# Attention inner loop regrouped to four key tiles per group, with the pending-work queue and the bias-split slots of the plan rearranged

A Trainium2 kernel in Tile, reviewed for correctness before it was run.

## The reference

~~~python
import numpy as np
import jax
import jax.numpy as jnp
def _softmax(x, axis=-1):
    return jax.nn.softmax(x, axis=axis)
def _gelu(x):
    return jax.nn.gelu(x, approximate=True)
def _silu(x):
    return jax.nn.silu(x)
def _sigmoid(x):
    return jax.nn.sigmoid(x)
def _layernorm(x, axis=-1, eps=1e-5):
    m = jnp.mean(x, axis=axis, keepdims=True)
    v = jnp.var(x, axis=axis, keepdims=True)
    return (x - m) / jnp.sqrt(v + eps)
def _scatter_add(tgt, idx, src, axis=0):
    return tgt.at[idx].add(src)
def _segment_sum(src, seg, n):
    return jax.ops.segment_sum(src, seg, n)
kernel_name = 'mk_conv_preact_d2_conv_nhwc768_00b6f5'
def setup_inputs(seed: int = 0):
    np.random.seed(seed)
    _w = jnp.asarray
    def _rec_inputs():
        import jax
        import jax.numpy as jnp
        _gk = jax.random.key(seed)
        x = -0.0005963 + 1.001 * jax.random.normal(jax.random.fold_in(_gk, 1), (4, 32, 32, 768), jnp.float32)
        return x
    x = _rec_inputs()
    def _L0_conv_setup():
        import jax, jax.numpy as jnp
        import numpy as np
        B, H, W, C = (4, 32, 32, 768)
        NH = 12
        HD = C // NH
        def _get_rel_pos(q_size, k_size, rel_pos):
            q_coords = jnp.arange(q_size)[:, None] * max(k_size / q_size, 1.0)
            k_coords = jnp.arange(k_size)[None, :] * max(q_size / k_size, 1.0)
            rel = (q_coords - k_coords + (k_size - 1) * max(q_size / k_size, 1.0)).astype(jnp.int32)
            return rel_pos[rel]
        key = jax.random.key(seed)
        ks = jax.random.split(key, 12)
        s = 1.0 / np.sqrt(C)
        return {'hidden_states': jax.random.normal(ks[0], (B, H, W, C), jnp.float32), 'Wq': jax.random.normal(ks[1], (C, C), jnp.float32) * s, 'bq': jax.random.normal(ks[2], (C,), jnp.float32) * 0.02, 'Wk': jax.random.normal(ks[3], (C, C), jnp.float32) * s, 'bk': jax.random.normal(ks[4], (C,), jnp.float32) * 0.02, 'Wv': jax.random.normal(ks[5], (C, C), jnp.float32) * s, 'bv': jax.random.normal(ks[6], (C,), jnp.float32) * 0.02, 'Wp': jax.random.normal(ks[7], (C, C), jnp.float32) * s, 'bp': jax.random.normal(ks[8], (C,), jnp.float32) * 0.02, 'rel_h': jax.random.normal(ks[9], (2 * H - 1, HD), jnp.float32) * 0.02, 'rel_w': jax.random.normal(ks[10], (2 * W - 1, HD), jnp.float32) * 0.02}
    _L0_conv_all = _L0_conv_setup()
    _L0_conv_in = {k: v for k, v in _L0_conv_all.items() if k in ('Wq', 'bq', 'Wk', 'bk', 'Wv', 'bv', 'Wp', 'bp', 'rel_h', 'rel_w', )}
    del _L0_conv_all
    def _L1_conv_setup():
        import jax, jax.numpy as jnp
        import numpy as np
        NUM_HEADS = 12
        HEAD_DIM = 64
        DIM = NUM_HEADS * HEAD_DIM
        EPS = 1e-05
        def layer_norm(x, g, b):
            m = jnp.mean(x, axis=-1, keepdims=True)
            v = jnp.mean(jnp.square(x - m), axis=-1, keepdims=True)
            return (x - m) * jax.lax.rsqrt(v + EPS) * g + b
        def dwconv3x3(x, w):
            return jax.lax.conv_general_dilated(x, w, window_strides=(1, 1), padding=[(1, 1), (1, 1)], dimension_numbers=('NHWC', 'HWIO', 'NHWC'), feature_group_count=x.shape[-1])
        key = jax.random.key(seed)
        ks = jax.random.split(key, 16)
        d = {}
        d['x'] = jax.random.normal(ks[0], (1, 64, 64, DIM), jnp.float32)
        d['w_qkv'] = jax.random.normal(ks[1], (3 * DIM, DIM), jnp.float32) * 0.02
        d['b_qkv'] = jnp.zeros((3 * DIM,), jnp.float32)
        d['w_pool_q'] = jax.random.normal(ks[2], (3, 3, 1, HEAD_DIM), jnp.float32) * 0.1
        d['w_pool_k'] = jax.random.normal(ks[3], (3, 3, 1, HEAD_DIM), jnp.float32) * 0.1
        d['w_pool_v'] = jax.random.normal(ks[4], (3, 3, 1, HEAD_DIM), jnp.float32) * 0.1
        d['g_q'] = jnp.ones((HEAD_DIM,), jnp.float32)
        d['b_q'] = jnp.zeros((HEAD_DIM,), jnp.float32)
        d['g_k'] = jnp.ones((HEAD_DIM,), jnp.float32)
        d['b_k'] = jnp.zeros((HEAD_DIM,), jnp.float32)
        d['g_v'] = jnp.ones((HEAD_DIM,), jnp.float32)
        d['b_v'] = jnp.zeros((HEAD_DIM,), jnp.float32)
        d['rel_pos_h'] = jax.random.normal(ks[5], (127, HEAD_DIM), jnp.float32) * 0.02
        d['rel_pos_w'] = jax.random.normal(ks[6], (127, HEAD_DIM), jnp.float32) * 0.02
        d['w_proj'] = jax.random.normal(ks[7], (DIM, DIM), jnp.float32) * 0.02
        d['b_proj'] = jnp.zeros((DIM,), jnp.float32)
        return d
    _L1_conv_all = _L1_conv_setup()
    _L1_conv_in = {k: v for k, v in _L1_conv_all.items() if k in ('w_qkv', 'b_qkv', 'w_pool_q', 'w_pool_k', 'w_pool_v', 'g_q', 'b_q', 'g_k', 'b_k', 'g_v', 'b_v', 'rel_pos_h', 'rel_pos_w', 'w_proj', 'b_proj', )}
    del _L1_conv_all
    return {
        "x": x,
        "L0_conv_Wq": _L0_conv_in["Wq"],
        "L0_conv_bq": _L0_conv_in["bq"],
        "L0_conv_Wk": _L0_conv_in["Wk"],
        "L0_conv_bk": _L0_conv_in["bk"],
        "L0_conv_Wv": _L0_conv_in["Wv"],
        "L0_conv_bv": _L0_conv_in["bv"],
        "L0_conv_Wp": _L0_conv_in["Wp"],
        "L0_conv_bp": _L0_conv_in["bp"],
        "L0_conv_rel_h": _L0_conv_in["rel_h"],
        "L0_conv_rel_w": _L0_conv_in["rel_w"],
        "L1_conv_w_qkv": _L1_conv_in["w_qkv"],
        "L1_conv_b_qkv": _L1_conv_in["b_qkv"],
        "L1_conv_w_pool_q": _L1_conv_in["w_pool_q"],
        "L1_conv_w_pool_k": _L1_conv_in["w_pool_k"],
        "L1_conv_w_pool_v": _L1_conv_in["w_pool_v"],
        "L1_conv_g_q": _L1_conv_in["g_q"],
        "L1_conv_b_q": _L1_conv_in["b_q"],
        "L1_conv_g_k": _L1_conv_in["g_k"],
        "L1_conv_b_k": _L1_conv_in["b_k"],
        "L1_conv_g_v": _L1_conv_in["g_v"],
        "L1_conv_b_v": _L1_conv_in["b_v"],
        "L1_conv_rel_pos_h": _L1_conv_in["rel_pos_h"],
        "L1_conv_rel_pos_w": _L1_conv_in["rel_pos_w"],
        "L1_conv_w_proj": _L1_conv_in["w_proj"],
        "L1_conv_b_proj": _L1_conv_in["b_proj"],
    }
def reference(x, L0_conv_Wq, L0_conv_bq, L0_conv_Wk, L0_conv_bk, L0_conv_Wv, L0_conv_bv, L0_conv_Wp, L0_conv_bp, L0_conv_rel_h, L0_conv_rel_w, L1_conv_w_qkv, L1_conv_b_qkv, L1_conv_w_pool_q, L1_conv_w_pool_k, L1_conv_w_pool_v, L1_conv_g_q, L1_conv_b_q, L1_conv_g_k, L1_conv_b_k, L1_conv_g_v, L1_conv_b_v, L1_conv_rel_pos_h, L1_conv_rel_pos_w, L1_conv_w_proj, L1_conv_b_proj):
    import jax
    import jax.numpy as jnp
    def _L0_conv_ref(hidden_states, Wq, bq, Wk, bk, Wv, bv, Wp, bp, rel_h, rel_w):
        import jax, jax.numpy as jnp
        import numpy as np
        B, H, W, C = (4, 32, 32, 768)
        NH = 12
        HD = C // NH
        def _get_rel_pos(q_size, k_size, rel_pos):
            q_coords = jnp.arange(q_size)[:, None] * max(k_size / q_size, 1.0)
            k_coords = jnp.arange(k_size)[None, :] * max(q_size / k_size, 1.0)
            rel = (q_coords - k_coords + (k_size - 1) * max(q_size / k_size, 1.0)).astype(jnp.int32)
            return rel_pos[rel]
        b, h, w, c = hidden_states.shape
        hw = h * w
        x = hidden_states.reshape(b, hw, c)
        def heads(t):
            return t.reshape(b, hw, NH, HD).transpose(0, 2, 1, 3).reshape(b * NH, hw, HD)
        q = heads(x @ Wq + bq)
        k = heads(x @ Wk + bk)
        v = heads(x @ Wv + bv)
        attn = jnp.einsum('bqd,bkd->bqk', q, k) / np.sqrt(HD)
        Rh = _get_rel_pos(h, h, rel_h)
        Rw = _get_rel_pos(w, w, rel_w)
        rq = q.reshape(b * NH, h, w, HD)
        rel_bias_h = jnp.einsum('bhwc,hkc->bhwk', rq, Rh)
        rel_bias_w = jnp.einsum('bhwc,wkc->bhwk', rq, Rw)
        attn = (attn.reshape(b * NH, h, w, h, w) + rel_bias_h[:, :, :, :, None] + rel_bias_w[:, :, :, None, :]).reshape(b * NH, hw, hw)
        attn = jax.nn.softmax(attn, axis=-1)
        out = jnp.einsum('bqk,bkd->bqd', attn, v)
        out = out.reshape(b, NH, h, w, HD).transpose(0, 2, 3, 1, 4).reshape(b, h, w, c)
        return out @ Wp + bp
    def _L1_conv_ref(x, w_qkv, b_qkv, w_pool_q, w_pool_k, w_pool_v, g_q, b_q, g_k, b_k, g_v, b_v, rel_pos_h, rel_pos_w, w_proj, b_proj):
        import jax, jax.numpy as jnp
        import numpy as np
        NUM_HEADS = 12
        HEAD_DIM = 64
        DIM = NUM_HEADS * HEAD_DIM
        EPS = 1e-05
        def layer_norm(x, g, b):
            m = jnp.mean(x, axis=-1, keepdims=True)
            v = jnp.mean(jnp.square(x - m), axis=-1, keepdims=True)
            return (x - m) * jax.lax.rsqrt(v + EPS) * g + b
        def dwconv3x3(x, w):
            return jax.lax.conv_general_dilated(x, w, window_strides=(1, 1), padding=[(1, 1), (1, 1)], dimension_numbers=('NHWC', 'HWIO', 'NHWC'), feature_group_count=x.shape[-1])
        B, H, W, _ = x.shape
        nh, hd = (NUM_HEADS, HEAD_DIM)
        scale = hd ** (-0.5)
        qkv = x @ w_qkv.T + b_qkv
        qkv = qkv.reshape(B, H, W, 3, nh, hd).transpose(3, 0, 4, 1, 2, 5)
        qkv = qkv.reshape(3, B * nh, H, W, hd)
        q, k, v = (qkv[0], qkv[1], qkv[2])
        q = layer_norm(dwconv3x3(q, w_pool_q), g_q, b_q)
        k = layer_norm(dwconv3x3(k, w_pool_k), g_k, b_k)
        v = layer_norm(dwconv3x3(v, w_pool_v), g_v, b_v)
        ori_q = q
        qf = q.reshape(B * nh, H * W, hd)
        kf = k.reshape(B * nh, H * W, hd)
        vf = v.reshape(B * nh, H * W, hd)
        attn = jnp.einsum('bqc,bkc->bqk', qf * scale, kf)
        coords = jnp.arange(H)
        rel_idx = coords[:, None] - coords[None, :] + (H - 1)
        Rh = rel_pos_h[rel_idx]
        Rw = rel_pos_w[rel_idx]
        r_q = qf.reshape(B * nh, H, W, hd)
        rel_h = jnp.einsum('bhwc,hkc->bhwk', r_q, Rh)
        rel_w = jnp.einsum('bhwc,wkc->bhwk', r_q, Rw)
        attn = attn.reshape(B * nh, H, W, H, W) + rel_h[:, :, :, :, None] + rel_w[:, :, :, None, :]
        attn = jax.nn.softmax(attn.reshape(B * nh, H * W, H * W), axis=-1)
        o = attn @ vf
        o = o.reshape(B * nh, H, W, hd) + ori_q
        o = o.reshape(B, nh, H, W, hd).transpose(0, 2, 3, 1, 4).reshape(B, H, W, nh * hd)
        return o @ w_proj.T + b_proj
    def _gn(v, G=32, eps=1e-5):
        B_, H_, W_, C_ = v.shape
        g = v.reshape(B_, H_, W_, G, C_ // G)
        m = jnp.mean(g, axis=(1, 2, 4), keepdims=True)
        s = jnp.var(g, axis=(1, 2, 4), keepdims=True)
        return ((g - m) / jnp.sqrt(s + eps)).reshape(v.shape)
    def _ln_c(v, eps=1e-6):
        m = jnp.mean(v, axis=-1, keepdims=True)
        s = jnp.var(v, axis=-1, keepdims=True)
        return (v - m) / jnp.sqrt(s + eps)
    def _ln_t(v, eps=1e-5):
        m = jnp.mean(v, axis=-1, keepdims=True)
        s = jnp.var(v, axis=-1, keepdims=True)
        return (v - m) / jnp.sqrt(s + eps)
    def _to_tokens(v):
        B_, H_, W_, C_ = v.shape
        return v.reshape(B_, H_ * W_, C_)
    def _from_tokens(t, like):
        return t.reshape(like.shape)
    x = x + _L0_conv_ref(_gn(x), L0_conv_Wq, L0_conv_bq, L0_conv_Wk, L0_conv_bk, L0_conv_Wv, L0_conv_bv, L0_conv_Wp, L0_conv_bp, L0_conv_rel_h, L0_conv_rel_w)
    x = x + _L1_conv_ref(_gn(x), L1_conv_w_qkv, L1_conv_b_qkv, L1_conv_w_pool_q, L1_conv_w_pool_k, L1_conv_w_pool_v, L1_conv_g_q, L1_conv_b_q, L1_conv_g_k, L1_conv_b_k, L1_conv_g_v, L1_conv_b_v, L1_conv_rel_pos_h, L1_conv_rel_pos_w, L1_conv_w_proj, L1_conv_b_proj)
    return x
~~~

## The kernel before

This version passed the check below.

~~~python
from contextlib import ExitStack
import numpy as np
import concourse.bass as bass
import concourse.tile as tile
from concourse import mybir
from concourse._compat import with_exitstack
F32 = mybir.dt.float32
F32R = mybir.dt.float32r
I32 = mybir.dt.int32
AF = mybir.ActivationFunctionType
ALU = mybir.AluOpType
AX = mybir.AxisListType
PSUM = bass.MemoryType.PSUM
P = 128
B = 4
S = 32
T = S * S
C = 768
NC = C // P
D = 64
HALF = T // 2
QC = 512
NKT = T // P
SCALE = D**-0.5
EPS = 1e-5
BIAS = (0, 24)
TAPS = 48
LN = 75
NSMALL = 81
IDENT, GROUP, CENTRE, HEADS, ONES = 0, P, 2 * P, 3 * P, 3 * P + 2
NCONST = 3 * P + 2 + D
LIMIT = 1e15
@with_exitstack
def two_layers(ctx: ExitStack, tc: tile.TileContext, keep, x_in, wqkv, wproj, rels, vrow, small, const, onehot, out):
    nc = tc.nc
    pool = lambda name, bufs, **kw: ctx.enter_context(tc.tile_pool(name=name, bufs=bufs, **kw))
    fixed = pool("fixed", 1)
    dram = pool("dram", 1, space=bass.MemoryType.DRAM)
    xnp = pool("xnp", 2)
    wp = pool("wp", 2)
    work = pool("work", 2)
    one = pool("one", 1)
    stat = pool("stat", 3)
    ps_s = pool("ps_s", 2, space=PSUM)
    ps_av = pool("ps_av", 1, space=PSUM)
    ps_m = pool("ps_m", 3, space=PSUM)
    def bank(name):
        return ps_m.tile([P, 512], F32, tag="bank", name=name)
    def halves(ps, a, b, start=True, stop=True):
        for lo in (0, D):
            nc.tensor.matmul(ps[lo : lo + D], a[:, lo : lo + D], b, start=start, stop=stop)
    nc.scalar.preload_act_table_set("natural_log_exp_and_others")
    E = mybir.EngineType
    ctx.enter_context(tc.manual_schedule(engines={E.PE, E.DVE, E.Activation, E.Pool}))
    cst = fixed.tile([P, NCONST], F32, tag="cst", name="cst")
    nc.sync.dma_start(cst, const)
    ident = cst[:, IDENT : IDENT + P]
    sm = fixed.tile([P, NSMALL], F32, tag="sm", name="sm")
    nc.sync.dma_start(sm, small)
    def col(c, lo=0, hi=P):
        return sm[lo:hi, c : c + 1]
    def rsqrt(v, n, name):
        ln = stat.tile([P, n], F32, tag=f"ln{n}", name=f"ln_{name}")
        nc.scalar.activation(ln, v, AF.Ln)
        r = stat.tile([P, n], F32, tag=f"r{n}", name=f"r_{name}")
        nc.scalar.activation(r, ln, AF.Exp, scale=-0.5)
        t = stat.tile([P, n], F32, tag=f"t{n}", name=f"t_{name}")
        nc.vector.tensor_mul(t, r, r)
        nc.vector.tensor_mul(t, t, v)
        nc.vector.tensor_scalar(t, t, -0.5, 1.5, ALU.mult, ALU.add)
        nc.vector.tensor_mul(r, r, t)
        return r
    stages = [(b0 + k, layer) for b0 in range(0, B, 2) for layer in range(2) for k in range(2)]
    items = [(b, layer, hp) for b, layer in stages for hp in range(NC)]
    mid = [dram.tile([C, T], F32, tag=f"mid{b}", name=f"mid{b}") for b in range(B)]
    def rows(x):
        return x.rearrange("(p n) t -> p n t", n=NC)
    xns = {}
    weights = {}
    uses = [(i, s) for i in range(len(items)) for s in range(3)]
    uses.sort(key=lambda u: (u[0] - 1) * 16 + ((0, 5, 11), (-8, -4, 2))[items[u[0]][1]][u[1]])
    def load_xn(stage):
        b, layer = stage
        xn = xnp.tile([P, NC, T], F32, tag="xn", name="xn")
        src = rows(mid[b] if layer else x_in[b])
        for n in range(NC):
            nc.sync.dma_start(xn[:, n, :], src[:, n, :])
        xns[stage] = xn
    def load_weights(n):
        if n >= len(uses):
            return
        i, s = uses[n]
        _, layer, hp = items[i]
        if layer == 0 and s == 2:
            bv = wp.tile([P, P], F32, tag="bv", name="bv")
            nc.sync.dma_start(bv, vrow[:, hp * P : (hp + 1) * P].to_broadcast([P, P]))
            weights[i, "bv"] = bv
        w = wp.tile([P, NC, P], F32, tag="wqkv", name="wqkv_t", bufs=3)
        nc.sync.dma_start(w, wqkv[layer, hp, :, s])
        weights[i, s] = w
    def group_norm(stage):
        xn = xns[stage]
        st = stat.tile([P, NC * 2, 6], F32, tag="bn", name="bn", bufs=1)
        for n in range(NC):
            for h in range(2):
                nc.vector.bn_stats(st[:, 2 * n + h, :], xn[:, n, h * HALF : (h + 1) * HALF])
            if n in (1, 3):
                yield
        mv = stat.tile([P, 2], F32, tag="mv", name="mv")
        nc.vector.bn_aggr(mv, st.rearrange("p a b -> p (a b)"))
        yield
        group = cst[:, GROUP : GROUP + P]
        ps = bank("gn_mean")
        nc.tensor.matmul(ps[:, 0:1], group, mv[:, 0:1], start=True, stop=True)
        mean = stat.tile([P, 1], F32, tag="gmean", name="gmean")
        nc.vector.tensor_copy(mean, ps[:, 0:1])
        d = stat.tile([P, 1], F32, tag="gd", name="gd")
        nc.vector.tensor_sub(d, mv[:, 0:1], mean)
        nc.vector.scalar_tensor_tensor(d, d, d, mv[:, 1:2], ALU.mult, ALU.add)
        yield
        ps = bank("gn_var")
        nc.tensor.matmul(ps[:, 0:1], group, d, start=True, stop=True)
        v = stat.tile([P, 1], F32, tag="gv", name="gv")
        nc.vector.tensor_scalar(v, ps[:, 0:1], EPS, None, ALU.add)
        yield
        r = rsqrt(v, 1, "gn")
        yield
        for n in range(NC):
            nc.vector.tensor_scalar(xn[:, n, :], xn[:, n, :], mean, r, ALU.subtract, ALU.mult)
            if n % 2:
                yield
    load_xn(stages[0])
    rel = fixed.tile([P, 4, 2 * S - 1], F32, tag="rel", name="rel")
    for j in range(2):
        nc.sync.dma_start(rel[j * D : (j + 1) * D], rels.rearrange("t d r -> d t r"))
    sk = fixed.tile([P, NSMALL], F32, tag="sk", name="sk")
    nc.vector.tensor_scalar(sk, sm, SCALE, None, ALU.mult)
    pbias = fixed.tile([P, NC], F32, tag="pbias", name="pbias")
    ones = fixed.tile([P, T], F32R, tag="ones", name="ones")
    plain = one.tile([P, T], F32, tag="whole", name="plain")
    for j in range(2):
        nc.sync.dma_start(plain[j * D : (j + 1) * D, :], onehot)
    nc.scalar.copy(ones, plain)
    pads = []
    for i in range(2):
        pad = fixed.tile([P, S + 2, S + 2], F32, tag=f"pad{i}", name=f"pad{i}")
        nc.gpsimd.memset(pad, 0.0)
        pads.append(pad)
    seen = fixed.tile([P, 2 * len(items) * (T // QC)], F32, tag="seen", name="seen")
    n_pads = [0]
    class Pair:
        def __init__(self, i):
            self.i = i
            self.b, self.layer, self.hp = items[i]
            self.y, self.pad, self.sq, self.c = {}, {}, {}, {}
        def column(self, s):
            return BIAS[self.layer] + 6 * s + self.hp
        def product(self, s, h):
            xn, w = xns[self.b, self.layer], weights[self.i, s]
            ps = bank("qkv")
            for n in range(NC):
                halves(ps, w[:, n, :], xn[:, n, h * HALF : (h + 1) * HALF], n == 0, n == NC - 1)
            if h:
                load_weights(uses.index((self.i, s)) + 3)
            return ps
        def plain_v(self, h):
            if h == 0:
                self.vt = work.tile([P, NKT, P], F32, tag="vt", name="vt")
            xn, w = xns[self.b, self.layer], weights[self.i, 2]
            ps = bank("v")
            tiles = range(h * (NKT // 2), (h + 1) * (NKT // 2))
            for t, g in enumerate(tiles):
                for n in range(NC):
                    halves(
                        ps[:, t * P : (t + 1) * P], xn[:, n, g * P : (g + 1) * P], w[:, n, :], n == 0, n == NC - 1
                    )
            if h:
                load_weights(uses.index((self.i, 2)) + 3)
            nc.vector.tensor_tensor(
                self.vt[:, tiles.start : tiles.stop, :], ps.rearrange("p (a c) -> p a c", c=P),
                weights[self.i, "bv"].unsqueeze(1).to_broadcast([P, NKT // 2, P]), ALU.add,
            )
        def put_q(self, ps, h, scale, bias):
            cols = slice(h * HALF, (h + 1) * HALF)
            if h == 0:
                self.q = work.tile([P, T], F32, tag="q", name="q", bufs=NC + 2)
                self.q_t = one.tile([P, T], F32, tag="q_t", name="q_t")
            nc.scalar.activation(self.q[:, cols], ps, AF.Identity, bias=bias, scale=scale)
            turned = self.q_t.rearrange("p (b a) -> p a b", b=S)[:, h * (S // 2) : (h + 1) * (S // 2), :]
            nc.scalar.activation(
                turned, ps.rearrange("p (a b) -> p a b", b=S), AF.Identity, bias=bias, scale=scale
            )
        def put_k(self, ps, h, scale, bias):
            if h == 0:
                self.k = work.tile([P, T], F32, tag="k", name="k")
            nc.scalar.activation(self.k[:, h * HALF : (h + 1) * HALF], ps, AF.Identity, bias=bias, scale=scale)
        def plain(self, s, h):
            ps = self.product(s, h)
            c = self.column(s)
            if s == 0:
                self.put_q(ps, h, 1.0, col(c))
            else:
                self.put_k(ps, h, SCALE, sk[:, c : c + 1])
        def padded(self, s, h):
            if h == 0:
                self.pad[s] = pads[n_pads[0] % 2]
                n_pads[0] += 1
            ps = self.product(s, h)
            r = h * (S // 2) + 1
            nc.scalar.activation(
                self.pad[s][:, r : r + S // 2, 1 : S + 1], ps.rearrange("p (a b) -> p a b", b=S),
                AF.Identity, bias=col(self.column(s)),
            )
        def taps(self, s, lo, hi):
            if lo == 0:
                self.y[s] = work.tile([P, T], F32, tag="y", name="y")
            y3 = self.y[s].rearrange("p (a b) -> p a b", b=S)
            for t in range(lo, hi):
                window = self.pad[s][:, t // 3 : t // 3 + S, t % 3 : t % 3 + S]
                tap = col(TAPS + 9 * s + t)
                if t == 0:
                    nc.vector.tensor_scalar(y3, window, tap, None, ALU.mult)
                else:
                    nc.vector.scalar_tensor_tensor(y3, window, tap, y3, ALU.mult, ALU.add)
        def centre(self, s):
            y = self.y[s]
            self.c[s] = c = work.tile([P, T], F32, tag="c", name="c")
            self.sq[s] = sq = one.tile([P, T], F32, tag="sq", name="sq")
            for h in range(2):
                cols = slice(h * HALF, (h + 1) * HALF)
                ps = bank("ln_c")
                for t in range(NKT // 2):
                    g = h * (NKT // 2) + t
                    halves(ps[:, t * P : (t + 1) * P], y[:, g * P : (g + 1) * P], cst[:, CENTRE : CENTRE + P])
                nc.scalar.activation(sq[:, cols], ps, AF.Square)
                nc.scalar.copy(c[:, cols], ps)
        def squares(self, s):
            self.v = v = stat.tile([P, 2 * NKT], F32, tag="lnv", name="lnv")
            nc.vector.tensor_reduce(v, self.sq[s].rearrange("p (a d) -> p a d", d=D), AX.X, ALU.add)
            nc.vector.tensor_scalar(v, v, 1.0 / D, EPS, ALU.mult, ALU.add)
        def norm(self, s):
            r = rsqrt(self.v, 2 * NKT, "ln")
            c = self.c[s].rearrange("p (a d) -> p a d", d=D)
            dst = c
            if s == 2:
                self.vt = work.tile([P, NKT, P], F32, tag="vt", name="vt")
                dst = self.vt.rearrange("p t (j d) -> p (t j) d", d=D)
            nc.vector.tensor_tensor(dst, c, r.unsqueeze(2).to_broadcast([P, 2 * NKT, D]), ALU.mult)
        def back(self, s, h):
            ps = bank("ln_t")
            for t in range(NKT // 2):
                g = h * (NKT // 2) + t
                nc.tensor.transpose(ps[:, t * P : (t + 1) * P], self.c[s][:, g * P : (g + 1) * P], ident)
            g = LN + 2 * s
            if s == 0:
                self.put_q(ps, h, col(g), col(g + 1))
            else:
                self.put_k(ps, h, sk[:, g : g + 1], sk[:, g + 1 : g + 2])
        def positions(self, g):
            if g == 0:
                self.whole = one.tile([P, T], F32, tag="whole", name="whole")
            ps = bank("rel")
            for k in range(S // 2):
                at = g * (S // 2) + k
                for j in range(2):
                    rows = slice(j * D, (j + 1) * D)
                    for i, q in enumerate((self.q, self.q_t)):
                        lo = j * D + i * S
                        nc.tensor.matmul(
                            ps[lo : lo + S, k * S : (k + 1) * S],
                            rel[rows, 2 * self.layer + i, S - 1 - at : 2 * S - 1 - at],
                            q[rows, at * S : (at + 1) * S], start=True, stop=True,
                        )
            for j in range(2):
                lo = j * D
                nc.scalar.copy(self.whole[lo : lo + S, g * HALF : (g + 1) * HALF], ps[lo : lo + S, :])
                by_col = self.whole[lo + S : lo + D, :].rearrange("p (a b) -> p b a", b=S)
                nc.scalar.copy(
                    by_col[:, g * (S // 2) : (g + 1) * (S // 2), :],
                    ps[lo + S : lo + D, :].rearrange("p (b a) -> p b a", a=S),
                )
        def split(self):
            self.bias = work.tile([P, 2, T], F32R, tag="bias", name="bias")
            for h in range(2):
                cols = slice(h * HALF, (h + 1) * HALF)
                whole = self.whole[:, cols]
                high = work.tile([P, HALF], F32, tag="t", name="high", bufs=1)
                nc.vector.tensor_scalar(high.bitcast(I32), whole.bitcast(I32), -(1 << 12), None, ALU.bitwise_and)
                nc.scalar.copy(self.bias[:, 0, cols], high)
                nc.vector.tensor_tensor(self.bias[:, 1, cols], whole, high, ALU.subtract)
        def plan(self):
            Q, K, V = 0, 1, 2
            if not self.layer:
                return [
                    (0, lambda: self.plain(Q, 0)),
                    (2, lambda: self.plain(Q, 1)),
                    (4, lambda: self.positions(0)),
                    (5, lambda: self.plain(K, 0)),
                    (7, lambda: self.plain(K, 1)),
                    (8, lambda: self.positions(1)),
                    (14, lambda: self.split()),
                    (11, lambda: self.plain_v(0)),
                    (13, lambda: self.plain_v(1)),
                ]
            pieces = [
                (-8, lambda: self.padded(Q, 0)),
                (-6, lambda: self.padded(Q, 1)),
                (-4, lambda: self.padded(K, 0)),
                (-2, lambda: self.padded(K, 1)),
                (2, lambda: self.padded(V, 0)),
                (4, lambda: self.padded(V, 1)),
                (3, lambda: self.centre(Q)),
                (5, lambda: self.squares(Q)),
                (7, lambda: self.norm(Q)),
                (8, lambda: self.back(Q, 0)),
                (8, lambda: self.back(Q, 1)),
                (9, lambda: self.centre(K)),
                (10, lambda: self.positions(0)),
                (11, lambda: self.squares(K)),
                (12, lambda: self.positions(1)),
                (13, lambda: self.norm(K)),
                (13, lambda: self.centre(V)),
                (14, lambda: self.back(K, 0)),
                (14, lambda: self.back(K, 1)),
                (14, lambda: self.squares(V)),
                (14, lambda: self.split()),
                (15, lambda: self.norm(V)),
            ]
            taps = (
                (Q, -4, (2, 2, 2, 2, 1)),
                (K, 2, (2, 2, 2, 2, 1)),
                (V, 8, (2, 2, 3, 2)),
            )
            for s, r, counts in taps:
                lo = 0
                for n in counts:
                    pieces.append((r, lambda s=s, lo=lo, n=n: self.taps(s, lo, lo + n)))
                    r, lo = r + 1, lo + n
            return pieces
    late = []
    rest, found = [], ()
    def attend(pair, os):
        q, k, bias = pair.q, pair.k, pair.bias
        os.append(q)
        nonlocal late, found
        new = []
        for c in range(T // QC):
            cols = slice(c * QC, (c + 1) * QC)
            av = ps_av.tile([P, QC], F32, tag="av", name="av")
            acc = work.tile([P, 2, QC], F32, tag="acc", name="acc", bufs=1)
            def weigh(kt, e, av=av):
                for j in range(2):
                    nc.tensor.matmul(
                        av[j * D : (j + 1) * D, :], pair.vt[:, kt, j * D : (j + 1) * D], e[:, j, :],
                        start=(kt == 0), stop=(kt == NKT - 1),
                    )
            def add(kt, e, before, acc=acc):
                if kt:
                    nc.vector.tensor_tensor(acc, before if kt == 1 else acc, e, ALU.add)
            def copy(av=av):
                weighed = one.tile([P, QC], F32, tag="weighed", name="weighed")
                nc.scalar.copy(weighed, av)
                return (weighed,)
            def sums(weighed, acc=acc):
                z = bank("z")
                for j in range(2):
                    nc.tensor.matmul(
                        z[j * D : (j + 1) * D, :], cst[:, ONES : ONES + D], acc[:, j, :],
                        start=True, stop=True,
                    )
                t = work.tile([P, QC], F32, tag="t", name="t", bufs=1)
                nc.vector.tensor_scalar(t, z, 1e18, 1e-18, ALU.min, ALU.max)
                return weighed, t
            def inverse(weighed, t, c=c):
                at = 2 * (pair.i * (T // QC) + c)
                inv = work.tile([P, QC], F32, tag="inv", name="inv", bufs=1)
                nc.scalar.activation(inv, t, AF.Copy, accum_out=seen[:, at : at + 1])
                nc.scalar.activation(inv, t, AF.Ln)
                nc.scalar.activation(inv, inv, AF.Exp, scale=-1.0, accum_out=seen[:, at + 1 : at + 2])
                return weighed, t, inv
            def result(weighed, t, inv, cols=cols):
                nc.vector.scalar_tensor_tensor(t, t, -1.0, inv, ALU.mult, ALU.mult)
                nc.vector.scalar_tensor_tensor(inv, t, 2.0, inv, ALU.add, ALU.mult)
                if pair.layer:
                    nc.vector.tensor_tensor(inv, weighed, inv, ALU.mult)
                    nc.vector.scalar_tensor_tensor(q[:, cols], inv, col(LN + 4), q[:, cols], ALU.mult, ALU.add)
                else:
                    nc.vector.tensor_tensor(q[:, cols], weighed, inv, ALU.mult)
            before = None
            for kt in range(NKT):
                keys = slice(kt * P, (kt + 1) * P)
                ps = ps_s.tile([P, 2, QC], F32, tag="s", name="s")
                heads = [slice(j * D, (j + 1) * D) for j in range(2)]
                for j, rows in enumerate(heads):
                    nc.tensor.matmul(ps[:, j, :], k[rows, keys], q[rows, cols], start=True, stop=False)
                for part in range(2):
                    for j, rows in enumerate(heads):
                        nc.tensor.matmul(
                            ps[:, j, :], ones[rows, keys], bias[rows, part, cols], start=False, stop=part == 1
                        )
                e = work.tile([P, 2, QC], F32, tag="e", name="e", bufs=4)
                nc.scalar.activation(e, ps, AF.Exp)
                new.append((
                    lambda kt=kt, e=e, weigh=weigh: weigh(kt, e),
                    lambda kt=kt, e=e, before=before, add=add: add(kt, e, before),
                ))
                before = e
                if kt % 2 == 0:
                    continue
                for weighing, _ in late:
                    weighing()
                if rest:
                    found = rest.pop(0)(*found)
                for _, adding in late:
                    adding()
                late, new = new, []
                yield
                yield
                if kt == NKT - 1:
                    rest.extend((copy, sums, inverse, result))
                    found = ()
    def project(stage, os):
        b, layer = stage
        src, dst = rows(mid[b] if layer else x_in[b]), rows(out[b] if layer else mid[b])
        for m in range(NC):
            w = wp.tile([P, NC, P], F32, tag="wproj", name="wproj_t")
            nc.sync.dma_start(w, wproj[layer, :, :, m, :].rearrange("h p q -> p h q"))
            bias = col(BIAS[layer] + 18 + m)
            if layer:
                if b == 0:
                    ps = bank("pbias")
                    for n in range(NC):
                        nc.tensor.matmul(ps[:, 0:1], w[:, n, :], col(LN + 5), start=(n == 0), stop=(n == NC - 1))
                    nc.vector.tensor_tensor(pbias[:, m : m + 1], ps[:, 0:1], bias, ALU.add)
                bias = pbias[:, m : m + 1]
            for h in range(2):
                cols = slice(h * HALF, (h + 1) * HALF)
                x = wp.tile([P, HALF], F32, tag="x", name="x")
                nc.sync.dma_start(x, src[:, m, cols])
                ps = bank("proj")
                for n in range(NC):
                    halves(ps, w[:, n, :], os[n][:, cols], n == 0, n == NC - 1)
                nc.vector.scalar_tensor_tensor(x, ps, bias, x, ALU.add, ALU.add)
                nc.sync.dma_start(dst[:, m, cols], x)
                yield
    events = {}
    def at(step, piece):
        events.setdefault(step, []).append(piece)
    n_steps = NKT * (T // QC)
    oss = [[] for _ in stages]
    for k in range(1, len(stages)):
        first = (k - 1) * NC * n_steps
        at(first + n_steps, lambda k=k: load_xn(stages[k]))
        norm = group_norm(stages[k])
        for r in range(10):
            at(first + 2 * n_steps + 2 + 3 * r, lambda norm=norm: next(norm, None))
    pairs = [Pair(i) for i in range(len(items))]
    for i, pair in enumerate(pairs):
        for r, piece in pair.plan():
            at((i - 1) * n_steps + r, piece)
    for n in range(3):
        load_weights(n)
    for k, stage in enumerate(stages):
        steps = project(stage, oss[k])
        first = (k + 1) * NC * n_steps
        for r in range(2 * NC):
            at(first + 7 + 2 * r // 3, lambda steps=steps: next(steps, None))
    for _ in group_norm(stages[0]):
        pass
    for step in sorted(e for e in events if e < 0):
        for piece in events.pop(step):
            piece()
    step = 0
    for i, pair in enumerate(pairs):
        for _ in attend(pair, oss[i // NC]):
            for piece in events.pop(step, ()):
                piece()
            step += 1
    for weighing, adding in late:
        weighing()
        adding()
    for part in rest:
        found = part(*found)
    for step in sorted(events):
        for piece in events.pop(step):
            piece()
    total = stat.tile([P, 1], F32, tag="total", name="total")
    nc.vector.tensor_reduce(total, seen, AX.X, ALU.add)
    good = stat.tile([P, 1], F32, tag="good", name="good")
    nc.vector.tensor_scalar(good, total, LIMIT, None, ALU.is_lt)
    ps = bank("good")
    nc.tensor.matmul(ps[:1, :1], cst[:, ONES : ONES + 1], good, start=True, stop=True)
    bad = keep.tile([1, 1], mybir.dt.int32, tag="bad", name="bad")
    nc.vector.tensor_scalar(bad, ps[:1, :1], -1.0, 1.0 * P, ALU.mult, ALU.add)
    return bad
@with_exitstack
def general(ctx: ExitStack, tc: tile.TileContext, bad, x_in, wqkv, wproj, rels, vrow, small, const, onehot, out):
    nc = tc.nc
    QS = 256
    n_bad = nc.values_load(bad, min_val=0, max_val=2 * P)
    ctx.enter_context(tc.If(n_bad > 0))
    pool = lambda name, bufs, **kw: ctx.enter_context(tc.tile_pool(name=name, bufs=bufs, **kw))
    work = pool("g_work", 1)
    ps_s = pool("g_ps_s", 1, space=PSUM)
    ps_m = pool("g_ps_m", 2, space=PSUM)
    def sb(shape, name):
        return work.tile(shape, F32, tag=name, name=f"g_{name}")
    def bank(name):
        return ps_m.tile([P, 512], F32, tag="bank", name=f"g_{name}")
    cst = sb([P, NCONST], "cst")
    nc.sync.dma_start(cst, const)
    ident = cst[:, IDENT : IDENT + P]
    sm = sb([P, NSMALL], "sm")
    nc.sync.dma_start(sm, small)
    rel = sb([D, 4, 2 * S - 1], "rel")
    nc.sync.dma_start(rel, rels.rearrange("t d r -> d t r"))
    kaug = sb([P, 2, T], "kaug")
    for j in range(2):
        nc.sync.dma_start(kaug[D:P, j, :], onehot)
    pad = sb([P, S + 2, S + 2], "pad")
    nc.gpsimd.memset(pad, 0.0)
    x = sb([P, NC, T], "x")
    xn = sb([P, NC, T], "xn")
    y = sb([P, T], "y")
    sq = sb([P, T], "sq")
    qaug = sb([P, 2, T], "qaug")
    vt = sb([P, NKT, P], "vt")
    e = sb([P, T], "e")
    pt = sb([P, 2, NKT, QS], "pt")
    o = sb([P, QS], "o")
    w = sb([P, 3, NC, P], "w")
    wo = sb([P, NC, P], "wo")
    bias3 = sb([P, 3], "bias3")
    def col(c, lo=0, hi=P):
        return sm[lo:hi, c : c + 1]
    def rsqrt(v, n):
        r, t = sb([P, n], f"r{n}"), sb([P, n], f"t{n}")
        nc.scalar.activation(r, v, AF.Ln)
        nc.scalar.activation(r, r, AF.Exp, scale=-0.5)
        nc.vector.tensor_mul(t, r, r)
        nc.vector.tensor_mul(t, t, v)
        nc.vector.tensor_scalar(t, t, -0.5, 1.5, ALU.mult, ALU.add)
        nc.vector.tensor_mul(r, r, t)
        return r
    def group_norm():
        st, mv = sb([P, NC * 2, 6], "bn"), sb([P, 2], "mv")
        for n in range(NC):
            for h in range(2):
                nc.vector.bn_stats(st[:, 2 * n + h, :], x[:, n, h * HALF : (h + 1) * HALF])
        nc.vector.bn_aggr(mv, st.rearrange("p a b -> p (a b)"))
        group = cst[:, GROUP : GROUP + P]
        ps = bank("mean")
        nc.tensor.matmul(ps[:, 0:1], group, mv[:, 0:1], start=True, stop=True)
        mean, d, v = sb([P, 1], "mean"), sb([P, 1], "d"), sb([P, 1], "v")
        nc.vector.tensor_copy(mean, ps[:, 0:1])
        nc.vector.tensor_sub(d, mv[:, 0:1], mean)
        nc.vector.scalar_tensor_tensor(d, d, d, mv[:, 1:2], ALU.mult, ALU.add)
        ps = bank("var")
        nc.tensor.matmul(ps[:, 0:1], group, d, start=True, stop=True)
        nc.vector.tensor_scalar(v, ps[:, 0:1], EPS, None, ALU.add)
        r = rsqrt(v, 1)
        for n in range(NC):
            nc.vector.tensor_scalar(xn[:, n, :], x[:, n, :], mean, r, ALU.subtract, ALU.mult)
    def layer_norm(s):
        for h in range(2):
            cols = slice(h * HALF, (h + 1) * HALF)
            ps = bank("ln_c")
            nc.tensor.matmul(ps, cst[:, CENTRE : CENTRE + P], y[:, cols], start=True, stop=True)
            nc.scalar.activation(sq[:, cols], ps, AF.Square)
            nc.scalar.activation(y[:, cols], ps, AF.Copy, scale=col(LN + 2 * s))
        ps = bank("ln_v")
        for t in range(NKT):
            nc.tensor.matmul(
                ps[:, 2 * t : 2 * t + 2], sq[:, t * P : (t + 1) * P], cst[:, HEADS : HEADS + 2],
                start=True, stop=True,
            )
        v = sb([P, 2 * NKT], "lnv")
        nc.vector.tensor_scalar(v, ps[:, : 2 * NKT], EPS, None, ALU.add)
        r = rsqrt(v, 2 * NKT)
        wide = sq.rearrange("p (a d) -> p a d", d=D)
        nc.vector.tensor_copy(wide, r.unsqueeze(2).to_broadcast([P, 2 * NKT, D]))
        for h in range(2):
            ps = bank("ln_r")
            for t in range(NKT // 2):
                g = h * (NKT // 2) + t
                nc.tensor.transpose(ps[:, t * P : (t + 1) * P], sq[:, g * P : (g + 1) * P], ident)
            cols = slice(h * HALF, (h + 1) * HALF)
            nc.vector.tensor_tensor(y[:, cols], y[:, cols], ps, ALU.mult)
        nc.vector.tensor_scalar(y, y, col(LN + 2 * s + 1), None, ALU.add)
    def prepare(layer):
        y3 = y.rearrange("p (a b) -> p a b", b=S)
        for s in (2, 0, 1):
            for h in range(2):
                cols = slice(h * HALF, (h + 1) * HALF)
                ps = bank("qkv")
                for n in range(NC):
                    nc.tensor.matmul(ps, w[:, s, n, :], xn[:, n, cols], start=(n == 0), stop=(n == NC - 1))
                r = h * (S // 2) + 1
                to = pad[:, r : r + S // 2, 1 : S + 1] if layer else y3[:, r - 1 : r - 1 + S // 2, :]
                nc.scalar.activation(
                    to, ps.rearrange("p (a b) -> p a b", b=S), AF.Identity, bias=bias3[:, s : s + 1]
                )
            if layer:
                for t in range(9):
                    window = pad[:, t // 3 : t // 3 + S, t % 3 : t % 3 + S]
                    tap = col(TAPS + 9 * s + t)
                    if t == 0:
                        nc.vector.tensor_scalar(y3, window, tap, None, ALU.mult)
                    else:
                        nc.vector.scalar_tensor_tensor(y3, window, tap, y3, ALU.mult, ALU.add)
                layer_norm(s)
            if s == 2:
                for t in range(NKT):
                    ps = bank("v_t")
                    nc.tensor.transpose(ps[:, :P], y[:, t * P : (t + 1) * P], ident)
                    nc.scalar.copy(vt[:, t, :], ps[:, :P])
            for j in range(2):
                lo, hi = j * D, (j + 1) * D
                if s == 0:
                    nc.vector.tensor_copy(qaug[:D, j, :], y[lo:hi, :])
                elif s == 1:
                    nc.vector.tensor_scalar(kaug[:D, j, :], y[lo:hi, :], SCALE, None, ALU.mult)
        q4 = qaug.rearrange("p j (a b) -> p j a b", b=S)
        by_row = q4.rearrange("p j a b -> p a j b")
        by_col = q4.rearrange("p j a b -> p b j a")
        for g in range(S // 8):
            ps = bank("rel")
            for k in range(8):
                at = 8 * g + k
                lo, hi = S - 1 - at, 2 * S - 1 - at
                nc.tensor.matmul(
                    ps[D : D + S, k * 2 * S : (k + 1) * 2 * S],
                    rel[:, 2 * layer, lo:hi], q4[:D, :, at, :], start=True, stop=True,
                )
                nc.tensor.matmul(
                    ps[D + S : P, k * 2 * S : (k + 1) * 2 * S],
                    rel[:, 2 * layer + 1, lo:hi], q4[:D, :, :, at], start=True, stop=True,
                )
            split = ps.rearrange("p (k j c) -> p k j c", k=8, j=2)
            nc.scalar.copy(by_row[D : D + S, 8 * g : 8 * g + 8], split[D : D + S])
            nc.vector.tensor_copy(by_col[D + S : P, 8 * g : 8 * g + 8], split[D + S : P])
    def attend(layer):
        for c in range(T // QS):
            cols = slice(c * QS, (c + 1) * QS)
            for j in range(2):
                for t in range(QS // P):
                    q0 = c * QS + t * P
                    ps = ps_s.tile([P, 2, 512], F32, tag="s", name="g_s")
                    for h in range(2):
                        nc.tensor.matmul(
                            ps[:, h, :], qaug[:, j, q0 : q0 + P], kaug[:, j, h * HALF : (h + 1) * HALF],
                            start=True, stop=True,
                        )
                    flat = ps.rearrange("p a b -> p (a b)")
                    top, total, inv = sb([P, 1], "top"), sb([P, 1], "total"), sb([P, 1], "inv")
                    nc.vector.tensor_reduce(top, flat, AX.X, ALU.max, negate=True)
                    nc.scalar.activation(e, flat, AF.Exp, bias=top, accum_out=total)
                    nc.vector.reciprocal(inv, total)
                    nc.vector.tensor_scalar(e, e, inv, None, ALU.mult)
                    for kt in range(NKT):
                        tp = bank("tp")
                        nc.tensor.transpose(tp[:, :P], e[:, kt * P : (kt + 1) * P], ident)
                        nc.scalar.copy(pt[:, j, kt, t * P : (t + 1) * P], tp[:, :P])
            av = bank("av")
            for kt in range(NKT):
                for j in range(2):
                    nc.tensor.matmul(
                        av[j * D : (j + 1) * D, :QS], vt[:, kt, j * D : (j + 1) * D], pt[:, j, kt, :],
                        start=(kt == 0), stop=(kt == NKT - 1),
                    )
            if layer:
                for j in range(2):
                    lo, hi = j * D, (j + 1) * D
                    nc.vector.tensor_tensor(o[lo:hi, :], av[lo:hi, :QS], qaug[:D, j, cols], ALU.add)
            else:
                nc.vector.tensor_copy(o, av[:, :QS])
            for m in range(NC):
                ps = bank("proj")
                nc.tensor.matmul(ps[:, :QS], wo[:, m, :], o, start=True, stop=True)
                nc.vector.tensor_tensor(x[:, m, cols], ps[:, :QS], x[:, m, cols], ALU.add)
    with tc.For_i(0, B) as b:
        nc.sync.dma_start(x, x_in[b].rearrange("(p n) t -> p n t", n=NC))
        for layer in range(2):
            group_norm()
            for m in range(NC):
                nc.vector.tensor_scalar(x[:, m, :], x[:, m, :], col(BIAS[layer] + 18 + m), None, ALU.add)
            with tc.For_i(0, NC) as hp:
                nc.sync.dma_start(w, wqkv[layer, hp])
                nc.sync.dma_start(wo, wproj[layer, hp])
                by_pair = small[:, BIAS[layer] : BIAS[layer] + 18].rearrange("p (s h) -> p h s", h=NC)
                nc.sync.dma_start(bias3, by_pair[:, hp, :])
                prepare(layer)
                attend(layer)
        nc.sync.dma_start(out[b].rearrange("(p n) t -> p n t", n=NC), x)
def _laid_out(inp):
    f = {k: np.asarray(v) for k, v in inp.items()}
    x = np.ascontiguousarray(f["x"].reshape(B, T, C).transpose(0, 2, 1))
    w0 = np.stack([f[f"L0_conv_W{k}"].reshape(P, NC, NC, P) for k in "qkv"])
    w0 = w0.transpose(3, 1, 0, 2, 4)
    w1 = f["L1_conv_w_qkv"].reshape(3, NC, P, P, NC).transpose(1, 3, 0, 4, 2)
    p0 = f["L0_conv_Wp"].reshape(NC, P, P, NC).transpose(0, 1, 3, 2)
    p1 = f["L1_conv_w_proj"].reshape(P, NC, NC, P).transpose(2, 3, 1, 0)
    n = 2 * S - 1
    names = ("L0_conv_rel_h", "L0_conv_rel_w", "L1_conv_rel_pos_h", "L1_conv_rel_pos_w")
    rels = np.stack([f[k][:n][::-1].T for k in names])
    cols = [f[f"L0_conv_b{k}"].reshape(NC, P).T for k in "qkv"]
    cols += [f["L0_conv_bp"].reshape(P, NC)]
    cols += [f["L1_conv_b_qkv"].reshape(3 * NC, P).T, f["L1_conv_b_proj"].reshape(P, NC)]
    cols += [np.tile(f[f"L1_conv_w_pool_{k}"].reshape(9, D).T, (2, 1)) for k in "qkv"]
    for k in "qkv":
        cols += [np.tile(f[f"L1_conv_{v}_{k}"].reshape(D, 1), (2, 1)) for v in "gb"]
    eye = np.eye(P, dtype=np.float32)
    head = np.kron(np.eye(2), np.full((D, D), 1.0 / D))
    const = np.zeros((P, NCONST), np.float32)
    const[:, IDENT : IDENT + P] = eye
    const[:, GROUP : GROUP + P] = np.kron(np.eye(P // 4), np.full((4, 4), 0.25))
    const[:, CENTRE : CENTRE + P] = eye - head
    const[:, HEADS : HEADS + 2] = np.kron(np.eye(2), np.full((D, 1), 1.0 / D))
    const[:, ONES : ONES + D] = 1.0
    key = np.arange(T)
    onehot = np.concatenate([np.arange(S)[:, None] == key // S, np.arange(S)[:, None] == key % S])
    return {
        "x": x,
        "wqkv": np.ascontiguousarray(np.stack([w0, w1])),
        "wproj": np.ascontiguousarray(np.stack([p0, p1])),
        "rels": np.ascontiguousarray(rels),
        "vrow": np.ascontiguousarray(f["L0_conv_bv"].reshape(1, C)),
        "small": np.ascontiguousarray(np.concatenate(cols, axis=1)),
        "const": const,
        "onehot": onehot.astype(np.float32),
    }
def kernel(**inputs):
    import concourse.bacc as bacc
    from concourse.bass_utils import run_bass_kernel_spmd
    nc = bacc.Bacc("TRN2", target_bir_lowering=False, num_devices=1)
    arrays = {f"in_{k}": v for k, v in _laid_out(inputs).items()}
    args = [nc.dram_tensor(k, v.shape, mybir.dt.from_np(v.dtype), kind="ExternalInput").ap() for k, v in arrays.items()]
    out = nc.dram_tensor("out_0", (B, C, T), F32, kind="ExternalOutput").ap()
    with tile.TileContext(nc) as tc, tc.tile_pool(name="keep", bufs=1) as keep:
        bad = two_layers(tc, keep, *args, out)
        general(tc, bad, *args, out)
    r = run_bass_kernel_spmd(nc, [arrays], core_ids=[0])
    got = r.results[0]["out_0"]
    return np.ascontiguousarray(got.transpose(0, 2, 1)).reshape(B, S, S, C)
~~~

## The change

The attention loop used to work on two key tiles at a time and weigh each pair one round late through a list of deferred closures. It now computes scores and exponentials for four key tiles, adds them into the running denominator, runs other pieces, and then weighs the same four tiles, so TensorE gets longer runs of one kind of matmul and no weighing crosses a chunk or pair boundary. The output copy moves to the end of its own chunk. The three remaining normalisation steps are spread over the next chunk, and the relative-bias split is placed where its shared scratch buffer is free earlier.

~~~diff
--- before.py
+++ after.py
@@ -297,9 +297,9 @@
                     (4, lambda: self.positions(0)),
                     (5, lambda: self.plain(K, 0)),
                     (7, lambda: self.plain(K, 1)),
                     (8, lambda: self.positions(1)),
-                    (14, lambda: self.split()),
+                    (12, lambda: self.split()),
                     (11, lambda: self.plain_v(0)),
                     (13, lambda: self.plain_v(1)),
                 ]
             pieces = [
@@ -321,10 +321,10 @@
                 (13, lambda: self.norm(K)),
                 (13, lambda: self.centre(V)),
                 (14, lambda: self.back(K, 0)),
                 (14, lambda: self.back(K, 1)),
+                (14, lambda: self.split()),
                 (14, lambda: self.squares(V)),
-                (14, lambda: self.split()),
                 (15, lambda: self.norm(V)),
             ]
             taps = (
                 (Q, -4, (2, 2, 2, 2, 1)),
@@ -336,33 +336,25 @@
                 for n in counts:
                     pieces.append((r, lambda s=s, lo=lo, n=n: self.taps(s, lo, lo + n)))
                     r, lo = r + 1, lo + n
             return pieces
-    late = []
     rest, found = [], ()
     def attend(pair, os):
         q, k, bias = pair.q, pair.k, pair.bias
         os.append(q)
-        nonlocal late, found
-        new = []
+        nonlocal found
+        heads = [slice(j * D, (j + 1) * D) for j in range(2)]
+        def more():
+            nonlocal found
+            if rest:
+                found = rest.pop(0)(*found)
         for c in range(T // QC):
             cols = slice(c * QC, (c + 1) * QC)
-            av = ps_av.tile([P, QC], F32, tag="av", name="av")
-            acc = work.tile([P, 2, QC], F32, tag="acc", name="acc", bufs=1)
-            def weigh(kt, e, av=av):
-                for j in range(2):
-                    nc.tensor.matmul(
-                        av[j * D : (j + 1) * D, :], pair.vt[:, kt, j * D : (j + 1) * D], e[:, j, :],
-                        start=(kt == 0), stop=(kt == NKT - 1),
-                    )
-            def add(kt, e, before, acc=acc):
-                if kt:
-                    nc.vector.tensor_tensor(acc, before if kt == 1 else acc, e, ALU.add)
-            def copy(av=av):
+            def copy(av):
                 weighed = one.tile([P, QC], F32, tag="weighed", name="weighed")
                 nc.scalar.copy(weighed, av)
-                return (weighed,)
-            def sums(weighed, acc=acc):
+                return weighed
+            def sums(weighed, acc):
                 z = bank("z")
                 for j in range(2):
                     nc.tensor.matmul(
                         z[j * D : (j + 1) * D, :], cst[:, ONES : ONES + D], acc[:, j, :],
@@ -385,41 +377,45 @@
                     nc.vector.tensor_tensor(inv, weighed, inv, ALU.mult)
                     nc.vector.scalar_tensor_tensor(q[:, cols], inv, col(LN + 4), q[:, cols], ALU.mult, ALU.add)
                 else:
                     nc.vector.tensor_tensor(q[:, cols], weighed, inv, ALU.mult)
-            before = None
-            for kt in range(NKT):
-                keys = slice(kt * P, (kt + 1) * P)
-                ps = ps_s.tile([P, 2, QC], F32, tag="s", name="s")
-                heads = [slice(j * D, (j + 1) * D) for j in range(2)]
-                for j, rows in enumerate(heads):
-                    nc.tensor.matmul(ps[:, j, :], k[rows, keys], q[rows, cols], start=True, stop=False)
-                for part in range(2):
+            for g in range(0, NKT, 4):
+                es = []
+                for kt in range(g, g + 4):
+                    keys = slice(kt * P, (kt + 1) * P)
+                    ps = ps_s.tile([P, 2, QC], F32, tag="s", name="s")
                     for j, rows in enumerate(heads):
-                        nc.tensor.matmul(
-                            ps[:, j, :], ones[rows, keys], bias[rows, part, cols], start=False, stop=part == 1
-                        )
-                e = work.tile([P, 2, QC], F32, tag="e", name="e", bufs=4)
-                nc.scalar.activation(e, ps, AF.Exp)
-                new.append((
-                    lambda kt=kt, e=e, weigh=weigh: weigh(kt, e),
-                    lambda kt=kt, e=e, before=before, add=add: add(kt, e, before),
-                ))
-                before = e
-                if kt % 2 == 0:
-                    continue
-                for weighing, _ in late:
-                    weighing()
-                if rest:
-                    found = rest.pop(0)(*found)
-                for _, adding in late:
-                    adding()
-                late, new = new, []
+                        nc.tensor.matmul(ps[:, j, :], k[rows, keys], q[rows, cols], start=True, stop=False)
+                    for part in range(2):
+                        for j, rows in enumerate(heads):
+                            nc.tensor.matmul(
+                                ps[:, j, :], ones[rows, keys], bias[rows, part, cols], start=False, stop=part == 1
+                            )
+                    e = work.tile([P, 2, QC], F32, tag="e", name="e", bufs=4)
+                    nc.scalar.activation(e, ps, AF.Exp)
+                    es.append(e)
+                more()
+                if g == 0:
+                    av = ps_av.tile([P, QC], F32, tag="av", name="av")
+                    acc = work.tile([P, 2, QC], F32, tag="acc", name="acc", bufs=1)
+                    nc.vector.tensor_tensor(acc, es[0], es[1], ALU.add)
+                for e in es[2 * (g == 0) :]:
+                    nc.vector.tensor_tensor(acc, acc, e, ALU.add)
                 yield
                 yield
-                if kt == NKT - 1:
-                    rest.extend((copy, sums, inverse, result))
-                    found = ()
+                for t, e in enumerate(es):
+                    kt = g + t
+                    for j in range(2):
+                        nc.tensor.matmul(
+                            av[j * D : (j + 1) * D, :], pair.vt[:, kt, j * D : (j + 1) * D], e[:, j, :],
+                            start=(kt == 0), stop=(kt == NKT - 1),
+                        )
+                more()
+                if g + 4 == NKT:
+                    rest.extend((sums, inverse, result))
+                    found = (copy(av), acc)
+                yield
+                yield
     def project(stage, os):
         b, layer = stage
         src, dst = rows(mid[b] if layer else x_in[b]), rows(out[b] if layer else mid[b])
         for m in range(NC):
@@ -475,11 +471,8 @@
         for _ in attend(pair, oss[i // NC]):
             for piece in events.pop(step, ()):
                 piece()
             step += 1
-    for weighing, adding in late:
-        weighing()
-        adding()
     for part in rest:
         found = part(*found)
     for step in sorted(events):
         for piece in events.pop(step):
~~~

## The check

The check is the build for the chip, then a run in the instruction-level simulator with its race detector on. The run must end, and the outputs must be finite and agree with the reference within bounds. The ways it can end:

A. it passes
B. a data race: two accesses to the same memory (SBUF, PSUM or DRAM) that nothing orders, a PSUM bank conflict among them
C. a semaphore race: a wait that different increments can meet, or an increment or clear that is not ordered with a wait and can change what the wait sees
D. deadlock or hang: instructions wait on each other for ever, whether the build finds the cycle, the simulator stops, or the run times out
E. NaN or inf turns up in an output or on the way
F. wrong values: finite, but they differ from the reference by more than the check allows
G. a read of memory that was never written or still holds another tile's data, or an access out of bounds
H. the build refuses the kernel: no space, an operand or instruction that the hardware rules do not allow, or a check of the builder such as low-precision accumulation
I. the chip stops the program with an error

## The review, before the run

PE, DVE, ACT and Pool run in program order under `manual_schedule`. The main danger is therefore a first write that needs a slot whose last reader comes later in the program. Wrong step arithmetic comes second.

**Yield count.** `n_steps` is 16. A chunk has two groups (`g` = 0, 4) with four yields each, so 8 per chunk and 16 per pair. Chunk 1 yields steps 8–11 in its first group and 12–15 in its second. Events stay aligned with pairs.

**Pending queue.** `rest` gets `sums, inverse, result` at the end of a chunk, and `found = (copy(av), acc)` matches `sums(weighed, acc)`. The next chunk calls `more()` four times.
- `sums` runs before step 0, `inverse` before step 2, `result` before step 4, and the fourth call finds the list empty.
- The queue is therefore empty before the next `extend`, so `found` is never overwritten while still needed.
- `c=c` and `cols=cols` are still bound as defaults. `q` and `pair` are closures of their own `attend` call.
- `nonlocal found` inside `more` resolves through `attend` to `two_layers`.
- After the last pair, `for part in rest` drains all three steps before the final projection.

**Scratch `t`, bufs=1.** This place deserves the least trust. `high` in `split` shares the tag with `t` of `sums`/`inverse`/`result`. A split between `sums` and `result` would make DVE wait on its own later instruction.
- `t` now lives from before step 0 until before step 4 of each chunk; in chunk 1 that is steps 8 to 12.
- Layer 0 splits at step 12, whose pieces run at the yield after `more()` has emitted `result`. Layer 1 splits at 14. Both are clear, the first by one position.
- `whole` is complete by then: `positions(1)` runs at step 8 in layer 0 and step 12 in layer 1.

**`e`, bufs=4.** One group writes exactly four. Their readers (the DVE adds and the four weighings) all precede the next group's first Exp.

**`acc`, bufs=1.** The old `acc` is last read by the z matmul in `sums`. That is emitted by `more()` just before the new chunk's `tensor_tensor(acc, es[0], es[1], ALU.add)`. The z matmul follows this group's scores on PE, and those wait only on earlier Exps, so there is no cycle.

**`av`, one bank.** The copy to `weighed` follows the `kt == 7` matmul directly. The next write to `av` is in the next chunk. `weighed` is last read in `result`, before step 4, and rewritten only after that chunk's last weighing. `inv` is safe in the same way.

**PSUM.** `s` takes 2×2 banks, `av` 1 and `bank` 3, so eight as before. Each `s` tile is read by its Exp before a third one needs the slot. In `av`, `start` is set at `kt == 0` for each 64-partition half. The halves are different quadrants, so the clearing of written-bits does not cross (PSUM page of the Trainium skill).

**`bias`, `k`, `vt`, bufs=2.** Pair i's tile is made while pair i−1 attends. All reads for pair i−2 are already emitted, and weighing no longer spills into the next pair. `pair.vt` exists by step 15 and is first used after the next pair's step 1.

**`q`.** `result` for chunk 0 writes columns 0–511 while chunk 1 reads 512–1023. The last pair's result lands before step 4 of the next stage, and `project` starts at step 7.

**Layer 1 step 14.** Placing `split` ahead of `squares(V)` crosses no dependence: one uses `whole`/`t`/`bias`, the other `sq`/`lnv`.

**Numerics.** `es[2 * (g == 0) :]` skips two tiles only in the first group. The sum order e0+e1, +e2 … +e7 and the weigh order 0–7 are unchanged.

**Space and names.** No tag grows. `late` and `new` have no remaining users.

Chances: A 92%, B 1%, C 0.5%, D 3.5%, E 0.5%, F 1%, G 0.5%, H 0.5%, I 0.5%.

Forecast: A.

## The result

The version passed the check. It also gave the right result on a Trainium2 chip.

## Which parts matter

Each of these was run through the same check:

- the change without its part at lines 301 to 301 (from `(14, lambda: self.split()),`) of the kernel before: passed the check

## Why

**Shared scratch `t` (one slot).** `sums` writes `t` on VectorE and `result` reads it last. `split` asks for the same slot through `high = work.tile([P, HALF], F32, tag="t", name="high", bufs=1)`.

- A chunk calls `more()` four times: before its step 0, 2, 4 and 6. `rest.extend((sums, inverse, result))` queues three entries, so `result` is emitted before step 4 of the following chunk.
- In chunk 1 of a pair this makes `t` live from just before step 8 to just before step 12.
- Layer 0 splits at step 12 and layer 1 at step 14. Both come after `result` in code, so `high` waits only on earlier instructions.

The run with the layer 0 split left at step 14 also passed. The move from 14 to 12 is therefore not what makes the version correct; both places lie outside the live range. In the kernel before, `copy` was a fourth queue entry and `result` came just before step 14, so 14 was then the first step after the live range in that chunk.

Two slips here would deadlock, both not run:
- A split at step 8 to 11 puts the first write of `high` on VectorE ahead of `result` on the same in-order queue. The waiter stands first and the holder, the slot's last reader, stands behind it.
- Keeping `copy` in `rest` moves `result` back to just before step 14, and a split at 12 meets the same cycle.

**The exponentials (four slots).** One group writes exactly four `e` tiles. Their readers, the adds into `acc` and the weighing matmuls, are all emitted before the next group's first `nc.scalar.activation(e, ps, AF.Exp)`. No weighing spills into another group or pair any more, which is why `late` could go.

**`acc` and `av` (one slot each).** The matmuls on the old `acc` are in `sums`, which the first `more()` of a chunk emits before `nc.vector.tensor_tensor(acc, es[0], es[1], ALU.add)`. `found = (copy(av), acc)` emits the copy out of `av` right after its last matmul, and the next chunk's first weighing comes later. `weighed` is last read in `result` and rewritten only at the end of that chunk.

**The three `bank` slots.** `z` joins the ring at new positions. Every user of `bank` emits the reader of its tile within the same piece, before another tile is requested. No slot therefore waits on a reader that comes later in code.

**Step numbers.** Two groups of four yields give 8 steps per chunk and 16 per pair, which equals `n_steps = NKT * (T // QC)`. The last `result` of a stage lands before step 4 of the next stage (for the last stage, right after the loop), and `project` starts at `first + 7`. With two yields lost per group, pair 1 would already reach attention before the event that fills its `bias` (not run).

**Numbers.** `es[2 * (g == 0) :]` skips the two tiles already added, in the first group only. Without the slice those two of eight tiles would count twice in the denominator, giving finite but wrong values (not run). The order of additions and weighings is as before.

**Not settled.** The runs do not show how close any other slot is to a cycle, nor whether the change is faster. They also do not say whether `general`, guarded by `tc.If(n_bad > 0)`, ran.

## On a chip

The version gave the right result on a Trainium2 chip, so for these inputs the simulator's pass carried over. The check counts a PSUM bank conflict among its data races; on the chip, per the PSUM page of the Trainium skill, such a collision gives an error status and can give wrong data instead of stalling. Nothing shown gives a chip timing.

## The review in hindsight

The forecast was right. The deciding step was counting the `more()` calls against the yields: "`sums` runs before step 0, `inverse` before step 2, `result` before step 4". This gave `t` a live range of steps 8 to 12 in chunk 1, and the review then placed both splits outside it. The run with the layer 0 split back at 14 agrees with that range.

One argument was thinner than it looked. For `acc` the review says the scores ahead of the z matmul "wait only on earlier Exps". The scores also wait on `q`, `k` and `bias`, and z itself needs a `bank` slot. The review counted the three banks but did not check who frees them. The code closes this, because each piece that takes a bank also emits the read of it.

## What to carry to other kernels

When a software pipeline is regrouped under a fixed program order, recount the calls that drain the pending queue against the yields, and write the live range of each one-slot tag in step numbers. Then check that every other user of that tag is emitted outside the range, in code order on its engine. A moved slot in the plan may look like a needed repair; here the run without the layer 0 move passed too, so that move was not needed for the pass.
